# A change to a kernel

A Trainium2 kernel in raw Bass. Each change is traced through the code before it is run; then its result is given, and at the end why.

## The inputs

From the reference program:

~~~python
kernel_name = 'mk_gnn_resnorm_d1_gnn_r8_697fc6'
~~~

The reference program's inputs, by name, type and shape:

~~~text
x: float32 [6250, 256]
src: int32 [100000]
dst: int32 [100000]
L0_gnn_Wq: float32 [256, 256]
L0_gnn_bq: float32 [256]
L0_gnn_Wk: float32 [256, 256]
L0_gnn_bk: float32 [256]
L0_gnn_Wv: float32 [256, 256]
L0_gnn_bv: float32 [256]
L0_gnn_Wp: float32 [256, 256]
L0_gnn_bp: float32 [256]
L0_gnn_ln_g: float32 [256]
L0_gnn_ln_b: float32 [256]
L0_gnn_W1: float32 [1024, 256]
L0_gnn_b1: float32 [1024]
L0_gnn_W2: float32 [256, 1024]
L0_gnn_b2: float32 [256]
~~~

## The kernel

This version passes the check below. Parts that the changes do not touch are left out, as marked.

~~~python
import concourse.bass as bass
from concourse import mybir
from contextlib import ExitStack
P = 128
C, H = 256, 8
HD = C // H
HIDDEN = 4 * C
KC = C // P
FC = HIDDEN // P
ACC = C + H
KVW = 2 * C + H
TILES = 4
SLOTS = 8
HALF_TURN = SLOTS // 2
# ... lines 15 to 17 left out
PAIR_TILES = 2 * TILES
# ... lines 19 to 25 left out
ROOT_SHARE = float(C) ** -0.5
ROOT_STEPS = 3 + 3 + 5 + 1
NORM_STEPS = 2 + ROOT_STEPS
ROOT_MAGIC = float(0x5F3759DF)
NO_NODE = 1 << 20
SB = 2 * P
# ... lines 32 to 35 left out
CHECK_STEPS = 13
NODE_WEIGHTS_FROM = 16
BIAS_SPLIT = (14, 16, 18)
X_TILE = TILES - 1
# ... lines 40 to 52 stand in the diff
    PAIRS = BATCHES // 2
    TURNS = -(-(BATCHES + 3) // SLOTS)
    LOOPED = max(TURNS - 7, 0) // 2
    LOOP_FROM = 6 if LOOPED else TURNS - 1
    X_TURN = 2 if LOOPED else TURNS
    X_EARLY = X_FIRST + X_ODD
# ... lines 59 to 64 stand in the diff
    Q_UNITS = EARLY_Q + TURNS - 1
    Q_CHECKED = (PAIRS - 2) // 4
    ROWS = UNITS * SB
    KV_HALVES = sum(kv_halves(u) for u in range(UNITS))
    SUPERBLOCKS = -(-nodes // SB)
    FIRST_ROWS = nodes - (SUPERBLOCKS - 1) * SB
# ... lines 71 to 73 left out
def kv_halves(u):
    return 1 if u * SB + P >= NODES else 2
def x_turn(turn):
    return not isinstance(turn, int) or X_TURN <= turn < LOOP_FROM + 2 * LOOPED
def x_early(turn, i):
    p = 4 * turn + i // 2 if isinstance(turn, int) else X_ODD
    return X_FIRST + p if p < X_ODD else None
def x_tiles(turn, i):
    if not isinstance(turn, int):
        return (X_TILE,) if i == X_SLOT else ()
    return tuple(t for u, b, t in X_TILES if (u, b) == (turn, i))
def x_index(turn, i):
# ... lines 86 to 96 stand in the diff
    f32, f32r, i32 = mybir.dt.float32, mybir.dt.float32r, mybir.dt.int32
    ALU, ACT, AX = mybir.AluOpType, mybir.ActivationFunctionType, mybir.AxisListType
    kv_dram = nc.dram_tensor("kv_rows", [KV_HALVES * P, 2 * C], f32).ap()
    q_dram = nc.dram_tensor("q_rows", [Q_UNITS * SB, 2 * C], f32r).ap()
    q_rows_dram = q_dram.bitcast(f32)
    agg_dram = nc.dram_tensor("agg_rows", [ROWS, ACC], f32).ap()
    ctx, early = ExitStack(), ExitStack()
    with ctx:
        def sb(name, shape, dt=f32, stack=ctx):
            return stack.enter_context(nc.sbuf_tensor(name, shape, dt))
        def sem(name):
            return ctx.enter_context(nc.semaphore(name))
# ... lines 109 to 117 left out
        xq_sb = sb("xq_sb", [P, KC, SB])
# ... lines 119 to 125 left out
        b1_sb = sb("b1_sb", [P, FC])
        general_flag = sb("general_flag", [1, 1], i32)
        bases_sb = sb("bases_sb", [P, PAIRS + 1], i32)
        dloc = sb("dloc", [P, EDGE_COLS])
# ... lines 130 to 138 stand in the diff
        onehotT = sb("onehotT", [P, 4, 2 * P], f32r)
        onehot = sb("onehot", [P, 4, PAIR_TILES, WIN])
        qwin = sb("qwin", [P, 4, 2, C], f32r)
        acc_sb = sb("acc_sb", [P, 2, ACC])
# ... lines 143 to 155 left out
        hT = sb("hT", [P, KC, SB])
        hid = sb("hid", [P, FC, SB])
# ... lines 158 to 165 left out
        g_dst_sb = sb("g_dst_sb", [P, HALF], i32)
        g_dloc = sb("g_dloc", [P, HALF])
        bias_in = sb("bias_in", [1, 5 * C], f32, early)
        bias_lo = sb("bias_lo", [1, 5 * C], f32r, early)
        dst_sb = sb("dst_sb", [P, EDGE_COLS], i32, early)
        beyond = sb("beyond", [P, EDGE_COLS], f32, early)
        parts = sb("parts", [P, 3, PAIR_TILES + 1], f32, early)
        tile_start = sb("tile_start", [P, 2, TILES], f32, early)
        wkv_sb = sb("wkv_sb", [P, 2, KC, 2 * C], f32r, early)
        bkv_sb = sb("bkv_sb", [P, 2 * C], f32, early)
        xT_sb = sb("xT_sb", [P, X_SLOTS, KC, SB], f32, early)
        xT_parts = sb("xT_parts", [P, 2, 2, KC, SB], f32r, early)
        kv_out = sb("kv_out", [P, ST_SLOTS, 2, 2 * C], f32, early)
        early.close()
        kv = sb("kv", [P, SLOTS, TILES, KVW])
        prod = sb("prod", [P, 2, TILES * C])
        staged = sb("staged", [P, 2, ACC])
        clipped = sb("clipped", [P, 2, TILES * H])
        score = sb("score", [P, 2, TILES * H])
# ... lines 185 to 188 left out
        bank7 = ctx.enter_context(nc.psum_tensor("bank7", [P, 512], f32))
# ... lines 190 to 207 left out
        s_mm = sem("kv_projected")
# ... lines 209 to 226 left out
        s_kv = [sem(f"kv_in{t}") for t in range(SLOTS)]
        s_xsrc = sem("x_sources_in")
        s_xe = sem("early_x_rows_in")
        s_xg = sem("x_rows_in")
        s_xrow = sem("x_tile_copied")
        s_xkv = sem("x_kv_ready")
        s_xgT = sem("x_rows_transposed")
        s_xgTc = sem("x_columns_copied")
        s_xkvm = sem("x_rows_projected")
# ... lines 236 to 243 left out
        s_part = sem("tiles_summed")
# ... lines 245 to 308 left out
        def x_rows(k):
            if k >= X_EARLY:
                return xg[:, k - X_EARLY]
            return hid[:, k] if k < FC else z[:, k - FC]
        def exists(n, count):
            return 0 <= n < count if isinstance(n, int) else True
        def turns(eng, body):
            for turn in range(LOOP_FROM):
                body(turn, turn // 2, turn % 2)
            if LOOPED:
                with eng.Fori(LOOP_FROM // 2, LOOP_FROM // 2 + LOOPED) as r:
                    body(2 * r, r, 0)
                    body(2 * r + 1, r, 1)
            for turn in range(LOOP_FROM + 2 * LOOPED, TURNS):
                body(turn, turn // 2, turn % 2)
        def gathered(n):
            if not isinstance(n, int) or n < SLOTS:
                return TILES
            return sum((n // 2 * PAIR_TILES + 2 * t + n % 2) * P < EDGES for t in range(TILES))
        def moments_done(turn):
            return turn + max(turn - 2, 0) if isinstance(turn, int) else 2 * turn - 2
        def pairs_needed(s):
            return min(4 * s + 3, PAIRS) if isinstance(s, int) else 4 * s + 3
# ... lines 332 to 351 left out
        def gather_rows(rows, index):
            return nc.gpsimd.indirect_dma_start(
                out=rows, out_offset=None, in_=kv_dram,
                in_offset=bass.IndirectOffsetOnAxis(ap=index, axis=0))
# ... lines 356 to 369 left out
        def copy_wvT(bank=bank6):
            return nc.scalar.activation(wvT[:], bank[:], ACT.Copy)
# ... lines 372 to 401 left out
        def h_transposes():
            for k in range(KC):
                for a in range(2):
                    last = nc.tensor.transpose(bank7[:, k * SB + a * P:k * SB + (a + 1) * P],
                                               hn[:, a, k * P:(k + 1) * P], ident[:])
            return last
        def scale_hT():
            for k in range(KC):
                last = nc.scalar.activation(hT[:, k], bank7[:, k * SB:(k + 1) * SB], ACT.Identity,
                                            scale=lngb_sb[:, k, 0:1], bias=lngb_sb[:, k, 1:2])
            return last
        def ffn1_pair(pair, bank=bank7):
            for j in range(2):
                f = 2 * pair + j
                for k in range(KC):
                    last = nc.tensor.matmul(bank[:, j * SB:(j + 1) * SB],
# ... lines 418 to 420 left out
        def bias_pair(pair, bank=bank7):
            for j in range(2):
                f = 2 * pair + j
                last = nc.scalar.activation(hid[:, f], bank[:, j * SB:(j + 1) * SB], ACT.Identity,
# ... lines 425 to 444 left out
        def inverse_roots(tiles, step):
            y, v, half, r, t, shift = (root[:, tiles, c:c + 1] for c in range(6))
            step(nc.vector.tensor_scalar(v, mv[:, tiles, 1:2], EPS, None, ALU.add))
            step(nc.vector.tensor_scalar(half, v, -0.5, None, ALU.mult),
                 nc.vector.tensor_scalar(t.bitcast(i32), v.bitcast(i32), 1, None, ALU.logical_shift_right))
            step(nc.vector.tensor_scalar(y.bitcast(i32), t.bitcast(i32), -1.0, ROOT_MAGIC, ALU.mult, ALU.add))
# ... lines 451 to 469 left out
        def node_rows(s, dram, rows):
            if isinstance(s, int) and s == 0:
                return dram[0:FIRST_ROWS, :], rows[0:FIRST_ROWS, 0]
            return dram[bass.ds((s - 1) * SB + FIRST_ROWS, SB), :].rearrange("(a p) n -> p a n", p=P), rows[:]
# ... lines 474 to 484 left out
        def _(sp):
# ... lines 486 to 489 left out
            def load_unit(u):
# ... lines 491 to 493 left out
                sp.dma_start(xT_sb[:, u % X_SLOTS], xT[:, u * SB:(u + 1) * SB].rearrange("(k p) n -> p k n", p=P))\
# ... lines 495 to 508 left out
            def load_destination_rows(turn, t):
                cols = bass.ds(turn * (SLOTS * P) + t * (HALF_TURN * P), HALF_TURN * P)
# ... lines 511 to 520 left out
            sp.dma_start(x_src_sb[:], x_src).then_inc(s_xsrc, 16)
# ... lines 522 to 524 left out
            for u in range(UNITS):
                halves = kv_halves(u)
                sp.wait_ge(s_kvb, 2 * u + halves)
                sp.dma_start(kv_dram[u * SB:u * SB + halves * P, :].rearrange("(a p) n -> p a n", p=P),
# ... lines 529 to 542 left out
            def store_early_q(e):
                sp.wait_ge(s_qb, 2 * e + 2)
                sp.dma_start(q_rows_dram[e * SB:(e + 1) * SB, :].rearrange("(a p) n -> p a n", p=P),
                             unit_parts(early_q[e]))\
                    .then_inc(s_qst, 16)
            def first_q_windows():
                sp.wait_ge(s_qb, 2)
                for i in range(TILES):
# ... lines 551 to 553 left out
            def pair_base(p):
                sp.sem_inc(s_gate_sp, 1)
                return sp.value_load(bases_sb[0:1, bass.ds(p, 1)], min_val=0, max_val=NODES - 1)
            def load_q_windows(p, slot):
                if exists(p - 4, PAIRS):
                    sp.wait_ge(s_qe, 2 * p - 6)
                base = pair_base(p)
                for i in range(TILES):
                    sp.dma_start(row_parts(qwin[WIN * i:WIN * (i + 1), slot]),
                                 q_rows_dram[bass.ds(base + WINDOW_STARTS[i], WIN), :])\
                        .then_inc(s_qwin[slot], 16)
            def load_next_rows(turn, t):
# ... lines 566 to 574 stand in the diff
                    .then_inc(s_src[buffer], 16)
            def load_q_unit(turn):
                if exists(turn - 1, Q_UNITS - EARLY_Q):
                    sp.wait_ge(f_qm, 2 * turn - 1)
                    sp.sem_inc(s_gate_sp, 1)
                sp.dma_start(xq_sb[:], xT[:, bass.ds((turn + EARLY_Q) * SB, SB)].rearrange("(k p) n -> p k n", p=P))\
                    .then_inc(f_xq, 16)
            def store_q_unit(turn):
                sp.wait_ge(f_qb, 2 * turn + 2)
                sp.sem_inc(s_gate_sp, 1)
                sp.dma_start(q_rows_dram[bass.ds((turn + EARLY_Q) * SB, SB), :].rearrange("(a p) n -> p a n", p=P),
                             unit_parts(q_next[:]))\
                    .then_inc(f_qst, 16)
            def store_sums(p, slot):
                base = pair_base(p)
# ... lines 590 to 594 left out
                sp.dma_start(agg_dram[bass.ds(base, STORE_ROWS), :], acc_sb[FIRST_OUT:FIRST_OUT + STORE_ROWS, slot % 2])\
# ... lines 596 to 620 left out
            def edges(turn, r, parity):
                for i in range(SLOTS):
                    n = SLOTS * turn + i
                    done = 4 * turn + i // 2 - 2
                    if i == 0 and exists(turn - 1, Q_UNITS - EARLY_Q):
                        sp.wait_ge(f_qst, 16 * turn)
                    elif i == 0 and isinstance(turn, int) and turn > 0:
                        sp.wait_ge(f_qst, 16 * (Q_UNITS - EARLY_Q))
                    if i % 2 == 1 and exists(done, PAIRS):
                        store_sums(done, (i // 2 + 2) % 4)
                    if i % 2 == 0 and exists(4 * turn + i // 2 + 2, PAIRS):
                        load_q_windows(4 * turn + i // 2 + 2, (i // 2 + 2) % 4)
# ... lines 633 to 639 stand in the diff
                        load_q_unit(turn + 1)
                    if i == 1 and exists(turn - 4, SUPERBLOCKS):
                        store_nodes(turn - 4)
                    if i == 2 and exists(turn - 1, SUPERBLOCKS):
# ... lines 644 to 646 left out
                    if i == 5 and isinstance(turn, int) and turn == TURNS - 1:
# ... lines 648 to 660 left out
            for s in range(max(TURNS - 4, 0), SUPERBLOCKS - 1):
                store_nodes(s)
            for a in range(2):
                sp.wait_ge(f_out, SUPERBLOCKS + a)
                first = (last - 1) * SB + FIRST_ROWS + a * P
                sp.dma_start(out[first:first + P, :], y_out[:, a]).then_inc(f_st, 16)
            sp.wait_ge(f_st, 16 * (SUPERBLOCKS + 1))
            def general():
                sp.sem_inc(g_turn, 1)
                def window(w):
                    sp.wait_ge(g_turn, w * (HALVES * HALF) + 1)
                    sp.sem_inc(s_gate_sp, 1)
                    sp.dma_start(row_parts(qwin[:, 0]), q_rows_dram[bass.ds(w * P, P), :]).then_inc(g_q, 16)
                def group(n, g):
                    sp.wait_ge(g_turn, n * HALF + 1)
                    sp.sem_inc(s_gate_sp, 1)
                    sp.dma_start(src_sb[:, 0], edge_src[:, bass.ds(g * HALF, HALF)]).then_inc(g_src, 16)
                    sp.dma_start(g_dst_sb[:], edge_dst[:, bass.ds(g * HALF, HALF)]).then_inc(g_dst, 16)
                def store(w):
                    sp.wait_ge(g_turn, (w + 1) * (HALVES * HALF) + 1)
                    sp.sem_inc(s_gate_sp, 1)
                    sp.dma_start(agg_dram[bass.ds(w * P, P), :], acc_sb[:, 0]).then_inc(g_st, 16)
# ... lines 683 to 698 left out
        def _(pool):
# ... lines 700 to 702 left out
            nc.gpsimd.iota(iota_row[:], [[1, P]], base=0, channel_multiplier=0,
                           allow_small_or_imprecise_dtypes=True).then_inc(s_const, 1)
            nc.gpsimd.iota(iota_col[:], [[0, 1]], base=0, channel_multiplier=1,
                           allow_small_or_imprecise_dtypes=True).then_inc(s_const, 1)
            nc.gpsimd.memset(one_col[:], 1.0).then_inc(s_const, 1)
            nc.gpsimd.iota(node_ends[:], [[SB, CHECKED]], base=FIRST_ROWS, channel_multiplier=0,
                           allow_small_or_imprecise_dtypes=True).then_inc(s_const, 1)
            nc.gpsimd.iota(q_ends[:], [[SB, Q_CHECKED]], base=EARLY_Q * SB - STORE_ROWS, channel_multiplier=0,
                           allow_small_or_imprecise_dtypes=True).then_inc(s_const, 1)
            pool.wait_ge(s_const, 7)
            for i in range(TILES):
                if i:
                    pool.wait_ge(s_placer, i)
                nc.gpsimd.iota(place_row[WIN * i:WIN * (i + 1), :], [[0, 1]], base=WINDOW_STARTS[i],
                               channel_multiplier=1, allow_small_or_imprecise_dtypes=True).then_inc(s_placer, 1)
            nc.gpsimd.memset(one_rows[:].bitcast(f32), 1.0).then_inc(s_const, 1)
            pool.wait_ge(s_ident, 1)
            pool.wait_ge(s_placer, TILES)
# ... lines 721 to 728 stand in the diff
                    .then_inc(s_xe if k < X_EARLY else s_xg, 16)
            pool.wait_ge(s_chk, 8)
            pool.wait_ge(s_lo, 16)
            for t in range(min(ST_SLOTS, UNITS)):
                pool.wait_ge(s_kvst[t], 16 * (-(-(UNITS - t) // ST_SLOTS)))
            def edges(turn, r, parity):
                for i in range(SLOTS):
                    n = SLOTS * turn + i
                    buffer = 2 * parity + i // 4
                    if not exists(n, BATCHES):
# ... lines 739 to 745 stand in the diff
                            pool.sem_inc(s_gate_pool, 1)
                        if t == 2 and exists(n - SUM_LAG, BATCHES):
                            pool.wait_ge(s_part, n - SUM_LAG + 1)
                            pool.sem_inc(s_gate_pool, 1)
                        gather_rows(kv[:, i, t, 0:2 * C], src_sb[:, buffer, col:col + 1]).then_inc(s_kv[i], 16)
            turns(pool, edges)
            def general():
                def group(n, g):
                    pool.wait_ge(g_src, 16 * (n + 1))
                def tile(m, n, i):
                    pool.wait_ge(g_turn, m + 1)
                    pool.sem_inc(s_gate_pool, 1)
                    gather_rows(kv[:, 0, 0, 0:2 * C], src_sb[:, 0, i:i + 1]).then_inc(g_kv[i], 16)
# ... lines 759 to 761 left out
        def _(pe):
# ... lines 763 to 781 left out
            for u in range(UNITS):
                if u:
                    pe.wait_ge(s_xlo, u + 1)
                for a in range(kv_halves(u)):
# ... lines 786 to 788 left out
                    if n == 0:
                        first_rows(quad[:, 0, :]).then_inc(s_mm, 1)
# ... lines 791 to 794 left out
                    ) for k in range(KC)]).then_inc(s_mm, 1)
            def project_early_q(e):
                n = KV_HALVES + e
# ... lines 798 to 805 left out
            def subtract_early_q(e):
                pe.wait_ge(s_qb, 2 * e + 1)
                subtract_rounded(quad[:, (KV_HALVES + e) % 4], early_q[e]).then_inc(s_qm, 1)
# ... lines 809 to 813 left out
            def q_rows(n, slot, p, uses):
# ... lines 815 to 819 left out
                for part in range(2):
                    for i in range(TILES):
# ... lines 822 to 825 left out
            def sums(n, slot, p):
# ... lines 827 to 829 left out
                for i in range(TILES):
                    last = nc.tensor.matmul(bank4[WIN * i:WIN * (i + 1), 0:ACC],
                                            onehot[:, slot // 2, TILES * (slot % 2) + i, :], kv[:, slot, i, C:KVW],
                                            start=(slot % 2 == 0 and (i > 0 or not exists(p - 1, PAIRS))),
                                            stop=(slot % 2 == 1), skip_group_check=(i == 0))
                last.then_inc(s_part, 1)
# ... lines 836 to 845 left out
            def transpose_x(k, rows, bank=bank7, col=0):
                for j in range(KC):
                    last = nc.tensor.transpose(bank[:, col + j * P:col + (j + 1) * P], rows[:, j * P:(j + 1) * P], ident[:])
                last.then_inc(s_xgT, 1)
            def project_x(k, columns, bank=bank7):
                pe.wait_ge(s_xgTc, k + 1)
                bias_matmul(bank[:], BKV)
                for j in range(KC):
# ... lines 854 to 859 stand in the diff
                pe.wait_ge(s_lo, 16)
                pe.wait_ge(s_xq, EARLY_Q)
                project_early_q(0)
                pe.wait_ge(s_xe, 16 * X_EARLY)
                transpose_x(0, x_rows(0), bank7, 0)
                transpose_x(1, x_rows(1), bank7, SB)
# ... lines 866 to 870 left out
                project_x(0, hT[:, :, 0:P])
                subtract_early_q(1)
                pe.wait_ge(s_xgTc, X_FIRST)
                project_x(1, hT[:, :, P:SB], bank4)
                pe.wait_ge(s_kvb, KV_HALVES)
                pe.wait_ge(s_qb, 2 * EARLY_Q)
                q_rows(0, 0, 0, 1)
                pe.wait_ge(s_xkv, 1)
                project_x(2, xgT)
# ... lines 880 to 886 left out
            def project_out(s):
                pe.wait_ge(f_wvTc, s + 1)
                if isinstance(s, int) and s == 0:
# ... lines 890 to 896 left out
            def ffn1(s, pair):
                pe.wait_ge(f_hT, s + 1)
                if pair == 0 and isinstance(s, int) and s == 0:
# ... lines 900 to 903 left out
            def ffn2(s, part):
                if part == 0 and isinstance(s, int) and s == 0:
# ... lines 906 to 915 left out
            def edges(turn, r, parity):
                for i in range(SLOTS):
                    n = SLOTS * turn + i
                    if exists(n + 1, BATCHES):
                        q_rows(n + 1, (i + 1) % SLOTS, 4 * turn + (i + 1) // 2, turn + (i + 1) // SLOTS + 1)
# ... lines 921 to 935 stand in the diff
                early_x = x_early(turn, i)
                if early_x and i % 2 == 0:
                    pe.wait_ge(s_xkv, early_x)
                    transpose_x(early_x, x_rows(early_x))
                if early_x and i % 2 == 1:
                    project_x(early_x, xgT)
# ... lines 942 to 952 stand in the diff
                    pe.wait_ge(f_qb, 2 * turn + 1)
                    subtract_rounded(bank6, q_next).then_inc(f_qm, 1)
                if i == 3 and exists(turn - 1, SUPERBLOCKS):
                    transpose_wv(turn - 1)
                if i == 4 and exists(turn - 1, SUPERBLOCKS):
                    project_out(turn - 1)
                if i == 7 and not ends and exists(turn - 1, SUPERBLOCKS):
                    transpose_h(turn - 1)
                if i >= 5 and not ends and exists(turn - 2, SUPERBLOCKS):
                    ffn2(turn - 2, i - 5)
# ... lines 963 to 993 left out
            for a, bank in enumerate((bank5, bank6)):
                rows = bank[:, 0:C]
                bias_matmul(rows, B2)
                for f in range(FC):
                    if a == 0:
                        pe.wait_ge(f_tail, FC + f + 1)
                    done = nc.tensor.matmul(rows, hid[:, f, a * P:(a + 1) * P], w2_sb[:, f * C:(f + 1) * C],
                                            start=False, stop=(f == FC - 1))
                done.then_inc(f_f2, 1)
            def general():
                def tile(m, n, i):
# ... lines 1005 to 1011 left out
                    nc.tensor.matmul(bank5[:, 0:ACC], distance[:, 0:P], kv[:, 0, 0, C:KVW], start=True, stop=True)\
# ... lines 1013 to 1017 left out
                def nodes(s):
                    done = GENERAL_STEPS * s
                    pe.wait_ge(g_node, done + 3)
                    wv_transposes().then_inc(g_node, 1)
                    pe.wait_ge(g_node, done + 5)
                    out_projection().then_inc(g_node, 1)
                    done = done + 8 + NORM_STEPS + 1
                    pe.wait_ge(g_node, done)
                    h_transposes().then_inc(g_node, 1)
                    for pair in range(FC // 2):
                        pe.wait_ge(g_node, done + 2 + 2 * pair)
                        ffn1_pair(pair).then_inc(g_node, 1)
                    pe.wait_ge(g_node, done + 3 + FC)
# ... lines 1031 to 1034 left out
        def _(act):
            def x_high(u):
                act.wait_ge(s_x[u % X_SLOTS], 16 * (u // X_SLOTS + 1))
                if u >= 2:
                    act.wait_ge(s_mm, 2 * u - 2)
                nc.scalar.activation(xT_parts[:, u % 2, 0], xT_sb[:, u % X_SLOTS], ACT.Copy).then_inc(s_xhi, 1)
            def weight_high(t):
                act.wait_ge(s_w[t], 16)
                nc.scalar.activation(wkv_sb[:, 0, t], wqkv_in[:, t, C:3 * C], ACT.Copy).then_inc(s_whi, 1)
# ... lines 1044 to 1047 left out
            for u in range(1, UNITS):
                x_high(u)
                for e in range(EARLY_Q):
                    if u == min(e + 2, UNITS - 1):
                        nc.scalar.activation(early_x[e], xT_sb[:, e], ACT.Copy).then_inc(s_xq, 1)
                if u == min(BIAS_SPLIT[0], UNITS - 1):
                    act.wait_ge(s_rows, 16 * 3)
                    nc.scalar.activation(bias_rows[0:1], bias_in[:], ACT.Copy).then_inc(s_bias, 1)
            def transposed_onehots(p, slot, uses):
# ... lines 1057 to 1059 left out
                nc.scalar.activation(distance[:], dst_rows[:, slot // 2, slot % 2 * 2 * P:(slot % 2 + 1) * 2 * P],
                                     ACT.Abs, bias=minus_start[:, bass.ds(p, 1)]).then_inc(s_dist, 1)
# ... lines 1062 to 1065 left out
            def exponent(n, slot):
# ... lines 1067 to 1069 left out
                first = EX_COL + slot % 2 * TILES * H
                nc.scalar.activation(bank5[:, first:first + TILES * H], clipped[:, slot % 2], ACT.Exp, scale=SCALE)
                nc.scalar.activation(kv[:, slot, :, 2 * C:KVW],
                                     clipped[:, slot % 2].rearrange("p (i h) -> p i h", h=H),
                                     ACT.Exp, scale=SCALE).then_inc(s_exp, 1)
            def stage(p, slot):
                act.wait_ge(s_part, 2 * p + 2)
                if exists(p - 2, PAIRS):
                    act.wait_ge(s_mrg, p - 1)
                nc.scalar.activation(staged[:, slot % 2], bank4[:, 0:ACC], ACT.Copy).then_inc(s_stc, 1)
            def copy_sums(p, slot):
# ... lines 1081 to 1083 left out
                nc.scalar.activation(acc_sb[:, slot % 2], bank4[:, 0:ACC], ACT.Copy).then_inc(s_accc, 1)
            def select_carry(p, slot):
                nc.scalar.activation(place[:, slot % 2, 0:1], carry_all[:, bass.ds(p, 1)], ACT.Copy).then_inc(s_csel, 1)
            def copy_q(turn):
# ... lines 1088 to 1090 left out
                nc.scalar.activation(q_next[:, :, 0], q_of(bank6[:]), ACT.Copy).then_inc(f_qb, 1)
            def copy_q_rest(turn):
                act.wait_ge(f_qm, 2 * turn + 2)
                nc.scalar.activation(q_next[:, :, 1], q_of(bank6[:]), ACT.Copy).then_inc(f_qb, 1)
            def copy_x_rows(turn):
# ... lines 1096 to 1104 stand in the diff
                nc.scalar.activation(xgT[:].rearrange("p k n -> p (k n)"), bank7[:, 0:KC * P], ACT.Copy)\
                    .then_inc(s_xgTc, 1)
            def copy_x_kv(k, batch, tile, bank=bank7):
                turn, i = batch
                act.wait_ge(s_xkvm, k + 1)
                if exists(turn - 1, TURNS):
                    act.wait_ge(s_part, SLOTS * (turn - 1) + i + 1)
                nc.scalar.activation(kv[:, i, tile, 0:2 * C], bank[:], ACT.Copy).then_inc(s_xkv, 1)
            def early_q_part(e, part):
                act.wait_ge(s_qm, 2 * e + part + 1)
                nc.scalar.activation(early_q[e][:, :, part], q_of(quad[:, (KV_HALVES + e) % 4]), ACT.Copy)\
                    .then_inc(s_qb, 1)
            def first_x_columns():
                act.wait_ge(s_xgT, 2)
                nc.scalar.activation(hT[:].rearrange("p k (a n) -> p a k n", n=P),
                                     bank7[:].rearrange("p (a k n) -> p a k n", k=KC, n=P), ACT.Copy).then_inc(s_xgTc, 2)
            def third_x_columns():
                act.wait_ge(s_xgT, 3)
                nc.scalar.activation(xgT[:].rearrange("p k n -> p (k n)"), bank4[:, 0:KC * P], ACT.Copy)\
                    .then_inc(s_xgTc, 1)
            def first_x_tiles():
# ... lines 1126 to 1129 left out
                for k, (turn, i, tile) in enumerate(X_TILES[0:X_FIRST]):
                    copy_x_kv(k, (turn, i), tile, (bank7, bank4, bank7)[k])
            def row_moments(rows, first, steps):
                tiles = slice(first, first + 2)
                for a in range(2):
                    done = nc.scalar.activation(hn[:, a], rows[:, a], ACT.Copy,
                                                accum_out=row_sums[:, first + a:first + a + 1])
                done.then_inc(f_sum, 1)
                act.wait_ge(f_sum, steps + 1)
                nc.scalar.activation(mv[:, tiles, 0], row_sums[:, tiles], ACT.Copy, scale=1.0 / C)
                nc.scalar.activation(minus_mean[:, tiles], row_sums[:, tiles], ACT.Copy, scale=-ROOT_SHARE / C)\
                    .then_inc(f_sum, 1)
                act.wait_ge(f_sum, steps + 2)
                for a in range(2):
                    done = nc.scalar.activation(hn[:, a], rows[:, a], ACT.Square, scale=ROOT_SHARE,
                                                bias=minus_mean[:, first + a:first + a + 1],
                                                accum_out=mv[:, first + a, 1:2])
                done.then_inc(f_mom, 1)
# ... lines 1148 to 1178 left out
            def gelu(s, fs=range(FC)):
                act.wait_ge(f_ev, 4 * s + 4)
                done = gelu_hidden(fs)
                if fs.stop == FC:
                    done.then_inc(f_gelu, 1)
            def last_gelus(s):
                act.wait_ge(f_f2, s)
                for f in range(FC):
# ... lines 1187 to 1199 stand in the diff
                    copy_q_rest(turn)
                if i + 4 == X_SLOT and x_turn(turn):
                    copy_x_rows(turn)
# ... lines 1203 to 1209 stand in the diff
                    copy_wv(turn - 1)
                if i == 4 and not ends and exists(turn - 2, SUPERBLOCKS):
                    gelu(turn - 2)
                if i == 1 and not ends and exists(turn - 3, SUPERBLOCKS):
                    z_moments(turn)
                if i == 5 and not ends and exists(turn - 1, SUPERBLOCKS):
                    x2_moments(turn)
                if i == 7 and not ends and exists(turn - 1, SUPERBLOCKS):
                    scale_h(turn - 1)
                if i == 7 and exists(turn - 3, SUPERBLOCKS):
                    norm_out(turn - 1)
            def edges(turn, r, parity):
                for i in range(SLOTS):
                    n = SLOTS * turn + i
                    if exists(n - 1, BATCHES):
                        exponent(n - 1, (i - 1) % SLOTS)
                    done = 4 * turn + i // 2 - 2
                    if i % 2 == 0 and exists(done, PAIRS):
                        copy_sums(done, (i // 2 + 2) % 4)
                    if i % 2 == 0 and exists(done + 1, PAIRS):
# ... lines 1230 to 1236 stand in the diff
                        gelu(SUPERBLOCKS - 3, range(FC // 2, FC))
                    if i % 2 == 0 and exists(4 * turn + i // 2 + 2, PAIRS):
                        transposed_onehots(4 * turn + i // 2 + 2, (i // 2 + 2) % 4, turn + i // 4 + 1)
# ... lines 1240 to 1242 left out
            nc.scalar.activation(minus_ident[:], ident[:], ACT.Copy, scale=-1.0)
# ... lines 1244 to 1247 left out
            nc.scalar.activation(bank5[:, IOTA_COL:IOTA_COL + WIN], iota_row[:, 0:WIN], ACT.Copy).then_inc(s_iota, 1)
# ... lines 1249 to 1272 left out
            def general():
                def tile(m, n, i):
                    act.wait_ge(g_ohT, m + 1)
                    nc.scalar.activation(onehotT[:, 0, 0:P], bank4[:, 0:P], ACT.Copy).then_inc(g_ohTc, 1)
                    act.wait_ge(g_clip, m + 1)
                    nc.scalar.activation(kv[:, 0, 0, 2 * C:KVW], clipped[:, 0, 0:H], ACT.Exp, scale=SCALE)\
                        .then_inc(g_exp, 1)
                general_tiles(act, tile=tile)
                def nodes(s):
                    done = GENERAL_STEPS * s
                    act.wait_ge(g_node, done + 4)
                    copy_wvT().then_inc(g_node, 1)
                    done = done + 8 + NORM_STEPS + 1
                    act.wait_ge(g_node, done + 1)
                    scale_hT().then_inc(g_node, 1)
                    for pair in range(FC // 2):
                        act.wait_ge(g_node, done + 3 + 2 * pair)
                        bias_pair(pair).then_inc(g_node, 1)
                    act.wait_ge(g_node, done + 2 + FC)
# ... lines 1292 to 1295 left out
        def _(dve):
# ... lines 1297 to 1300 left out
            def add_biases(u):
                for a in range(kv_halves(u)):
                    n = 2 * u + a
                    dve.wait_ge(s_mm, n + 1)
# ... lines 1305 to 1320 left out
            def copy_last_pair(kind, values):
                for odd in range(2):
                    full = (LAST_TILES + 1 - odd) // 2
                    cols = slice(TILES * odd, TILES * odd + full)
                    if full:
                        done = nc.vector.tensor_copy(parts[:, kind, cols],
                                                     values[:, last_pair + cols.start:last_pair + cols.stop])
                if REST and LAST_TILES < PAIR_TILES:
                    c = TILES * (LAST_TILES % 2) + LAST_TILES // 2
                    done = nc.vector.tensor_copy(parts[0:REST, kind, c:c + 1],
                                                 values[0:REST, last_pair + c:last_pair + c + 1])
                return done
            def check_step(k):
# ... lines 1334 to 1338 left out
                if k == 1:
                    dve.wait_ge(s_dloc, 1)
                    dve.wait_ge(s_placer, TILES)
                    for i in range(TILES):
                        nc.vector.memset(tile_start[:, :, i], float(WINDOW_STARTS[i])).then_inc(s_tstart, 1)
                    dve.wait_ge(s_tstart, TILES)
# ... lines 1345 to 1373 left out
                if k == 11:
                    dve.wait_ge(s_chk, 2)
                    for kind, values, op in kinds:
                        done = nc.vector.tensor_reduce(margins[:, (0, 2, 1)[kind]:(0, 2, 1)[kind] + 1], parts[:, kind],
                                                       AX.X, op)
                    done.then_inc(s_chk, 3)
# ... lines 1380 to 1425 left out
            def onehots(p, slot):
                if exists(p - 1, PAIRS):
                    dve.wait_ge(s_exp, 2 * p - 1)
                if exists(p - 4, PAIRS):
                    dve.wait_ge(s_part, 2 * p - 6)
                nc.vector.tensor_tensor(onehot[:, slot],
                                        dloc[:, bass.ds(p * PAIR_TILES, PAIR_TILES)].unsqueeze(2)
                                        .broadcast_to([P, PAIR_TILES, WIN]),
# ... lines 1434 to 1443 stand in the diff
                nc.vector.tensor_tensor(prod[:, slot % 2].rearrange("p (i c) -> p i c", c=C), kv[:, slot, :, 0:C],
                                        quad[:, :, 0:C], ALU.mult).then_inc(s_prod, 1)
            def scores(n, slot):
                dve.wait_ge(s_prod, n + 1)
# ... lines 1448 to 1457 left out
            def weight(n, slot):
                dve.wait_ge(s_exp, n + 1)
                first = EX_COL + slot % 2 * TILES * H
                nc.vector.tensor_tensor(kv[:, slot, :, C:2 * C].rearrange("p i (h d) -> p i h d", d=HD),
                                        kv[:, slot, :, C:2 * C].rearrange("p i (h d) -> p i h d", d=HD),
                                        bank5[:, first:first + TILES * H].rearrange("p (i h) -> p i h", h=H)
                                        .unsqueeze(3).broadcast_to([P, TILES, H, HD]),
# ... lines 1465 to 1521 left out
            def node_steps(turn, i):
                ends = isinstance(turn, int) and turn == TURNS - 1
                if i == 1 and exists(turn - 2, SUPERBLOCKS):
                    residual_twice(turn - 2)
                if i == 3 and exists(turn - 1, SUPERBLOCKS):
                    normalise(turn - 1)
                if i == 5 and exists(turn - 1, SUPERBLOCKS):
                    residual(turn - 1)
                if i == 5 and ends:
                    norm_moments(turn - 1)
                if i == 6 and exists(turn - 1, SUPERBLOCKS):
                    if not ends:
                        dve.wait_ge(f_mom, moments_done(turn))
                    norm_roots(turn - 1)
            def edges(turn, r, parity):
                for i in range(SLOTS):
                    n = SLOTS * turn + i
# ... lines 1539 to 1545 stand in the diff
                        weight(n - 2, (i - 2) % SLOTS)
                    if i != 5:
                        node_steps(turn, i)
                    if exists(n, BATCHES):
                        scores(n, i)
                    if i == 5:
                        node_steps(turn, i)
# ... lines 1553 to 1577 left out
            def general():
# ... lines 1579 to 1595 left out
                def tile(m, n, i):
# ... lines 1597 to 1600 left out
                    nc.vector.tensor_tensor(prod[:, 0, 0:C], kv[:, 0, 0, 0:C], quad[:, 0, 0:C], ALU.mult)\
# ... lines 1602 to 1609 left out
                    nc.vector.tensor_tensor(kv[:, 0, 0, C:2 * C].rearrange("p (h d) -> p h d", d=HD),
                                            kv[:, 0, 0, C:2 * C].rearrange("p (h d) -> p h d", d=HD),
                                            kv[:, 0, 0, 2 * C:KVW].unsqueeze(2).broadcast_to([P, H, HD]),
# ... lines 1613 to 1648 left out
def kernel(**inputs):
# ... lines 1650 to 1655 left out
    fill = EDGE_COLS * P - EDGES
    src = np.concatenate([a["src"], np.zeros(fill, a["src"].dtype)])
    dst = np.concatenate([a["dst"], np.full(fill, NO_NODE, a["dst"].dtype)])
    order = np.arange(EDGE_COLS).reshape(PAIRS, TILES, 2).transpose(0, 2, 1).reshape(-1)
    tiles_dst = dst.reshape(EDGE_COLS, P)[order]
    rows_dst = np.full((TURNS * SLOTS, TILES, P), NO_NODE, dst.dtype)
    rows_dst[:BATCHES] = tiles_dst.reshape(BATCHES, TILES, P)
    firsts = np.minimum(np.arange(PAIRS) * PAIR_TILES * P, EDGES - 1)
    bases = np.concatenate([np.zeros(1, dst.dtype), dst[firsts[1:]], np.full(1, NODES - 1, dst.dtype)])
# ... lines 1665 to 1671 stand in the diff
        "b_rows": np.concatenate([a[p + "bp"], a[p + "b2"], a[p + "bk"], a[p + "bv"], a[p + "bq"]])[None],
        "ln_gb": np.stack([a[p + "ln_g"], a[p + "ln_b"]], axis=1).reshape(KC, P, 2).transpose(1, 0, 2),
        "w1T": a[p + "W1"].T, "b1": a[p + "b1"].reshape(FC, P).T,
        "w2T": a[p + "W2"].T,
        "edge_src": np.concatenate([src.reshape(EDGE_COLS, P)[order].T, np.zeros((P, 4 * HALF), src.dtype)], axis=1),
        "edge_dst": tiles_dst.T,
        "edge_dstT": np.repeat(rows_dst.transpose(1, 0, 2).reshape(TILES, -1), WIN, axis=0),
# ... lines 1679 to 1689 left out
~~~

## The check

Each version is built for the chip and then run in the instruction-level simulator with its race detector on. The run must end, and the outputs must be finite and agree with the reference within bounds. A version can fail by a data race, a semaphore race, a deadlock, NaN or inf, wrong values, a read of memory that it has not written, or a refusal by the build. The simulator fills memory that was never written with NaN and refuses most reads of bytes that still belong to an earlier tile. The race detector takes semaphore waits and drains, with what follows from them, as order. Queue order serves between TensorE's matmuls and transposes, except in the row-tile case below; on another engine it does not order a compute instruction's write after an earlier compute instruction's read, whatever the distance. It also counts as data races, when nothing orders them, two engines on one PSUM bank and 32-partition quadrant, reads included; two matmuls from different row tiles of one tiling mode into one bank and quadrant; and two Pool instructions in which different Q7 cores both read or both write the same 16 partitions, the cores being counted from each operand's start partition. A wait on an engine's compute instruction covers its earlier compute instructions. Most reads of SBUF or PSUM bytes last written under another tensor's name are refused, padding included.

## Change 1, to the kernel above

~~~diff
--- before.py
+++ after.py
@@ -40,13 +40,14 @@
 X_FIRST = 3
 X_ODD = 7
 X_SLOT = 7
+SECOND_SLOT = 6
 EX_COL = 0
 IOTA_COL = 2 * TILES * H
 GENERAL_STEPS = 15 + FC + 2 * NORM_STEPS
 def configure(nodes, edges):
     global NODES, EDGES, BATCHES, PAIRS, TURNS, HALVES, EDGE_COLS, FULL_TILES, REST
     global UNITS, ROWS, SUPERBLOCKS, FIRST_ROWS, WINDOWS, CHECKED, Q_UNITS, Q_CHECKED, LAST_TILES
-    global KV_HALVES, LOOPED, LOOP_FROM, X_TURN, X_TILES, X_EARLY
+    global KV_HALVES, LOOPED, LOOP_FROM, X_TURN, X_TILES, X_EARLY, X_SECOND, X_ROWS
     NODES, EDGES = nodes, edges
     HALVES = -(-edges // (P * HALF))
     BATCHES = HALVES * HALF // TILES
@@ -59,6 +60,8 @@
     X_TILES = [(0, 0, 3), (0, 1, 2), (0, 1, 3)]
     X_TILES += [divmod(2 * p + 5, SLOTS) + (X_TILE,) for p in range(X_ODD)]
     X_TILES += [(turn, X_SLOT, X_TILE) for turn in range(TURNS) if x_turn(turn)]
+    X_SECOND = [(turn, SECOND_SLOT, X_TILE) for turn in range(TURNS) if second_x(turn, turn % 2)]
+    X_ROWS = len(X_TILES) + len(X_SECOND)
     EDGE_COLS = BATCHES * TILES
     FULL_TILES, REST = divmod(edges, P)
     UNITS = max(-(-(nodes + STORE_ROWS) // SB), EARLY_Q)
@@ -86,11 +89,19 @@
     if not isinstance(turn, int):
         return turn + (x_index(LOOP_FROM, i) - LOOP_FROM)
     return max(k for k, (u, b, t) in enumerate(X_TILES) if (u, b) == (turn, i))
-def kv_done(turn, i):
+def second_x(turn, parity):
+    return parity == 1 and x_turn(turn)
+def second_tiles(turn, i, parity):
+    return 1 if i == SECOND_SLOT and second_x(turn, parity) else 0
+def x_count(turn, r):
+    return x_index(turn, X_SLOT) + (r - 1 if not isinstance(r, int) or r else 0)
+def kv_done(turn, i, r, parity):
     if isinstance(turn, int):
-        return sum(16 * (TILES - len(x_tiles(u, i))) for u in range(turn + 1))
-    each = 16 * (TILES - len(x_tiles(turn, i)))
-    return turn * each + (kv_done(LOOP_FROM, i) - LOOP_FROM * each)
+        return sum(16 * (TILES - len(x_tiles(u, i)) - second_tiles(u, i, u % 2)) for u in range(turn + 1))
+    even = 16 * (TILES - len(x_tiles(turn, i)))
+    both = 2 * even - 16 * second_tiles(turn, i, 1)
+    base = kv_done(LOOP_FROM, i, LOOP_FROM // 2, 0) - LOOP_FROM // 2 * both
+    return r * both + (base + parity * (both - even))
 configure(6250, 100000)
 def gnn_program(nc, xT, x, x_src, w_qkvT, b_kv, wpT, b_rows, ln_gb, w1T, b1, w2T, edge_src, edge_dst, edge_dstT,
                 bases, out):
@@ -130,9 +141,11 @@
         carry_all = sb("carry_all", [P, PAIRS])
         margins = sb("margins", [P, 6])
         least = sb("least", [1, 4])
-        xg = sb("xg", [P, max(len(X_TILES) - X_EARLY, 1), C])
+        xg = sb("xg", [P, max(X_ROWS - X_EARLY, 1), C])
         xgT = sb("xgT", [P, KC, P])
-        x_src_sb = sb("x_src_sb", [P, len(X_TILES)], i32)
+        second_rows = sb("second_rows", [P, C])
+        second_columns = sb("second_columns", [P, KC, P])
+        x_src_sb = sb("x_src_sb", [P, X_ROWS], i32)
         src_sb = sb("src_sb", [P, 4, HALF], i32)
         dst_rows = sb("dst_rows", [P, 2, HALF_TURN * P], i32)
         distance = sb("distance", [P, 2 * P])
@@ -566,9 +579,9 @@
                 sp.wait_ge(s_ohT, 4 * turn + 2 * t + 2)
                 sp.sem_inc(s_gate_sp, 1)
                 load_destination_rows(turn + 1, t)
-            def load_sources(turn, parity, t):
+            def load_sources(turn, r, parity, t):
                 for b in range(4):
-                    sp.wait_ge(s_kv[4 * t + b], kv_done(turn, 4 * t + b))
+                    sp.wait_ge(s_kv[4 * t + b], kv_done(turn, 4 * t + b, r, parity))
                     sp.sem_inc(s_gate_sp, 1)
                 buffer = 2 * parity + t
                 sp.dma_start(src_sb[:, buffer], edge_src[:, bass.ds((2 * turn + (4 + t)) * HALF, HALF)])\
@@ -633,7 +646,7 @@
                     if i % 4 == 0 and exists(turn + 1, TURNS):
                         load_next_rows(turn, i // 4)
                     if i % 4 == 3 and (not isinstance(turn, int) or 2 * turn + 4 + i // 4 < HALVES):
-                        load_sources(turn, parity, i // 4)
+                        load_sources(turn, r, parity, i // 4)
                     if i == 4 and exists(turn, Q_UNITS - EARLY_Q):
                         store_q_unit(turn)
                     if i == 4 and exists(turn + 1, Q_UNITS - EARLY_Q):
@@ -721,8 +734,8 @@
             nc.gpsimd.affine_select(out=ident[:], in_=ident[:], compare_op=ALU.not_equal, fill=1.0,
                                     base=0, pattern=[[-1, P]], channel_multiplier=1).then_inc(s_const, 1)
             pool.wait_ge(s_xsrc, 16)
-            for k in range(len(X_TILES)):
-                pool.wait_ge(s_mm, min(4 + 14 * k // 9, KV_HALVES))
+            for k in range(X_ROWS):
+                pool.wait_ge(s_mm, min(4 + 14 * k // 13, KV_HALVES))
                 nc.gpsimd.indirect_dma_start(
                     out=x_rows(k), out_offset=None, in_=x,
                     in_offset=bass.IndirectOffsetOnAxis(ap=x_src_sb[:, k:k + 1], axis=0))\
@@ -739,7 +752,7 @@
                         continue
                     if i % 4 == 0:
                         pool.wait_ge(s_src[buffer], 16 * (r + 1))
-                    for t in range(gathered(n) - len(x_tiles(turn, i))):
+                    for t in range(gathered(n) - len(x_tiles(turn, i)) - second_tiles(turn, i, parity)):
                         col = (i % 4) * TILES + t
                         if t == 0 and exists(n - Q_LAG, BATCHES):
                             pool.wait_ge(s_qe, n - Q_LAG + 1)
@@ -854,6 +867,11 @@
                     last = nc.tensor.matmul(bank[:], columns[:, j], wqkv_in[:, j, C:3 * C], start=False,
                                             stop=(j == KC - 1))
                 last.then_inc(s_xkvm, 1)
+            def transpose_second(turn, r):
+                pe.wait_ge(s_xrow, x_count(turn, r) + 2 - X_EARLY)
+                transpose_x(None, second_rows, bank7, SB)
+            def project_second(turn, r):
+                project_x(x_count(turn, r) + 1, second_columns)
             def first_rows_of_edges():
                 pe.wait_ge(s_w[KC], 16)
                 pe.wait_ge(s_bias, 2)
@@ -921,15 +939,21 @@
                     if i % 2 == 0 and exists(4 * turn + i // 2 - 2, PAIRS):
                         merge(4 * turn + i // 2 - 2, (i // 2 + 2) % 4)
                     if i != 5:
-                        node_steps(turn, i)
+                        node_steps(turn, i, r)
+                    if i + 3 == X_SLOT and second_x(turn, parity):
+                        transpose_second(turn, r)
                     if exists(n - 2, BATCHES):
                         sums(n - 2, (i - 2) % SLOTS, 4 * turn + (i - 2) // 2)
+                    if i + 3 == X_SLOT and second_x(turn, parity):
+                        project_second(turn, r)
+                    if i + 2 == X_SLOT and second_x(turn, parity):
+                        pe.wait_ge(s_xkv, x_count(turn, r) + 1)
                     if i == 5:
-                        node_steps(turn, i)
+                        node_steps(turn, i, r)
             def last_ffn1(s, pair, bank):
                 pe.wait_ge(f_hT, s + 1)
                 ffn1_pair(pair, quad[:, bank]).then_inc(f_f1, 1)
-            def node_steps(turn, i):
+            def node_steps(turn, i, r):
                 ends = isinstance(turn, int) and turn == TURNS - 1
                 if i <= 3 and exists(turn - 2, SUPERBLOCKS):
                     ffn1(turn - 2, i)
@@ -942,11 +966,11 @@
                 if i + 3 == X_SLOT and x_turn(turn):
                     if exists(turn - 2, SUPERBLOCKS):
                         pe.wait_ge(f_ev, 4 * (turn - 1))
-                    k = x_index(turn, X_SLOT)
-                    pe.wait_ge(s_xrow, k - X_EARLY + 1)
+                    k = x_count(turn, r)
+                    pe.wait_ge(s_xrow, k + (1 - X_EARLY))
                     transpose_x(k, distance)
                 if i + 2 == X_SLOT and x_turn(turn):
-                    project_x(x_index(turn, X_SLOT), xgT)
+                    project_x(x_count(turn, r), xgT)
                 if i == 1 and exists(turn, Q_UNITS - EARLY_Q):
                     project_q(turn)
                 if i == 2 and exists(turn, Q_UNITS - EARLY_Q):
@@ -1096,9 +1120,21 @@
                 k = x_index(turn, X_SLOT)
                 act.wait_ge(s_ohT, 4 * turn + 4)
                 if isinstance(turn, int) and turn == X_TURN:
-                    act.wait_ge(s_xg, 16 * (len(X_TILES) - X_EARLY))
+                    act.wait_ge(s_xg, 16 * (X_ROWS - X_EARLY))
                 nc.scalar.activation(distance[:], xg[:, bass.ds(k - X_EARLY, 1), :].rearrange("p k n -> p (k n)"),
                                      ACT.Copy).then_inc(s_xrow, 1)
+            def copy_second_rows(turn, r):
+                act.wait_ge(s_xgT, x_count(turn, r))
+                nc.scalar.activation(second_rows[:], xg[:, bass.ds(r + (len(X_TILES) - X_EARLY - 1), 1), :]
+                                     .rearrange("p k n -> p (k n)"), ACT.Copy).then_inc(s_xrow, 1)
+            def copy_second_columns(turn, r):
+                act.wait_ge(s_xgT, x_count(turn, r) + 2)
+                nc.scalar.activation(second_columns[:].rearrange("p k n -> p (k n)"), bank7[:, SB:SB + KC * P], ACT.Copy)\
+                    .then_inc(s_xgTc, 1)
+            def copy_second_kv(turn, r):
+                act.wait_ge(s_xkvm, x_count(turn, r) + 1)
+                act.wait_ge(s_part, SLOTS * (turn - 1) + SECOND_SLOT + 1)
+                nc.scalar.activation(kv[:, SECOND_SLOT, X_TILE, 0:2 * C], bank7[:], ACT.Copy).then_inc(s_xkv, 1)
             def copy_x_columns(k):
                 act.wait_ge(s_xgT, k + 1)
                 act.wait_ge(s_xkvm, k)
@@ -1187,13 +1223,13 @@
                     act.wait_ge(f_f1, 4 * s + f // 2 + 1)
                     nc.scalar.activation(hid[:, f], quad[:, (2, 3, 0, 1)[f // 2], f % 2 * SB:(f % 2 + 1) * SB],
                                          ACT.Gelu, bias=b1_sb[:, f:f + 1]).then_inc(f_tail, 1)
-            def node_steps(turn, i):
+            def node_steps(turn, i, r, parity):
                 ends = isinstance(turn, int) and turn == TURNS - 1
                 early_x = x_early(turn, i)
                 if early_x and i % 2 == 1:
                     copy_x_kv(early_x, X_TILES[early_x][0:2], X_TILE)
                 if i + 1 == X_SLOT and x_turn(turn):
-                    copy_x_kv(x_index(turn, X_SLOT), (turn, X_SLOT), X_TILE)
+                    copy_x_kv(x_count(turn, r) + second_tiles(turn, SECOND_SLOT, parity), (turn, X_SLOT), X_TILE)
                 if i == 2 and exists(turn, Q_UNITS - EARLY_Q):
                     copy_q(turn)
                 if i == 3 and exists(turn, Q_UNITS - EARLY_Q):
@@ -1203,7 +1239,7 @@
                 if early_x and i % 2 == 0:
                     copy_x_columns(early_x)
                 if i + 3 == X_SLOT and x_turn(turn):
-                    copy_x_columns(x_index(turn, X_SLOT))
+                    copy_x_columns(x_count(turn, r))
                 if i <= 3 and exists(turn - 2, SUPERBLOCKS):
                     ffn1_bias(turn - 2, i)
                 if i == 3 and exists(turn - 1, SUPERBLOCKS):
@@ -1230,7 +1266,13 @@
                         select_carry(done + 1, (i // 2 + 3) % 4)
                     if isinstance(turn, int) and n == BATCHES:
                         gelu(SUPERBLOCKS - 3, range(FC // 2))
-                    node_steps(turn, i)
+                    if i + 2 == X_SLOT and second_x(turn, parity):
+                        copy_second_kv(turn, r)
+                    node_steps(turn, i, r, parity)
+                    if i + 4 == X_SLOT and second_x(turn, parity):
+                        copy_second_rows(turn, r)
+                    if i + 3 == X_SLOT and second_x(turn, parity):
+                        copy_second_columns(turn, r)
                     if i % 2 == 1 and exists(done + 1, PAIRS):
                         stage(done + 1, (i // 2 + 3) % 4)
                     if isinstance(turn, int) and n == BATCHES + 1:
@@ -1434,10 +1476,14 @@
                                         bank5[:, IOTA_COL:IOTA_COL + WIN].unsqueeze(1)
                                         .broadcast_to([P, PAIR_TILES, WIN]),
                                         ALU.is_equal)
-            def products(n, slot, turn):
-                dve.wait_ge(s_kv[slot], kv_done(turn, slot) - 16 * (TILES - gathered(n)))
+            def products(n, slot, turn, r, parity):
+                dve.wait_ge(s_kv[slot], kv_done(turn, slot, r, parity) - 16 * (TILES - gathered(n)))
                 if x_tiles(turn, slot):
-                    dve.wait_ge(s_xkv, x_index(turn, slot) + 1)
+                    early = isinstance(turn, int) and turn < X_TURN
+                    done = x_index(turn, slot) if early else x_count(turn, r) + second_tiles(turn, SECOND_SLOT, parity)
+                    dve.wait_ge(s_xkv, done + 1)
+                if second_tiles(turn, slot, parity):
+                    dve.wait_ge(s_xkv, x_count(turn, r) + 1)
                 dve.wait_ge(s_qe, n + 1)
                 if exists(n - 2, BATCHES):
                     dve.wait_ge(s_score, n - 1)
@@ -1539,7 +1585,7 @@
                     if exists(n - 1, BATCHES):
                         clip(n - 1, (i - 1) % SLOTS)
                     if exists(n, BATCHES):
-                        products(n, i, turn)
+                        products(n, i, turn, r, parity)
                     if i % 2 == 0 and exists(4 * turn + i // 2, PAIRS):
                         onehots(4 * turn + i // 2, i // 2)
                     if exists(n - 2, BATCHES):
@@ -1665,7 +1711,7 @@
     arrays = {
         "xT": np.concatenate([x.T, np.zeros((C, (Q_UNITS + 1) * SB - NODES), x.dtype)], axis=1),
         "x": x,
-        "x_src": src.reshape(EDGE_COLS, P)[order][[(SLOTS * turn + i) * TILES + t for turn, i, t in X_TILES]].T,
+        "x_src": src.reshape(EDGE_COLS, P)[order][[(SLOTS * turn + i) * TILES + t for turn, i, t in X_TILES + X_SECOND]].T,
         "w_qkvT": np.concatenate([a[p + "Wq"], a[p + "Wk"], a[p + "Wv"]], axis=0).T,
         "b_kv": np.concatenate([a[p + "bk"], a[p + "bv"]])[None],
         "wpT": a[p + "Wp"].T,
~~~

### Trace

1. The diff, hunk by hunk.
 - Constants and `configure`: `SECOND_SLOT = 6`, `X_SECOND`, `X_ROWS`.
 - Index helpers: `second_x`, `second_tiles`, `x_count`, and a new `kv_done(turn, i, r, parity)`.
 - SBUF: `xg` and `x_src_sb` grow, `second_rows` and `second_columns` are new.
 - SP: `load_sources` passes `r` and `parity` (`s_kv`).
 - Pool: 43 x-row gathers with a new `s_mm` pace, and one gather fewer for slot 6 in odd x turns.
 - PE: `transpose_second` into bank7 columns 256 to 511, `project_second` into bank7, a wait on `s_xkv`, and new indices for the first x tile.
 - ACT: `copy_second_rows`, `copy_second_columns`, `copy_second_kv`, new indices, and a larger `s_xg` total.
 - DVE: `products` waits on new `s_kv` and `s_xkv` values.
 - Host: `x_src` gets the `X_SECOND` tiles.

2. Sizes. HALF is 16, from `col = (i % 4) * TILES + t`. Then HALVES = ceil(100000/2048) = 49, BATCHES = 196, PAIRS = 98, TURNS = ceil(199/8) = 25, LOOPED = 9, LOOP_FROM = 6 and X_TURN = 2. `x_turn` holds for turns 2 to 23. X_TILES has 3 + 7 + 22 = 32 entries, X_EARLY = 10, X_SECOND has turns 3, 5, ..., 23 = 11 entries, and X_ROWS = 43.

3. Does `x_count` number the tiles correctly? `x_index(t, 7)` is t + 8. Turn 2 gives 10. Turn 3 gives 11, with its second tile 12. Turn 4 gives 12 + 1 = 13. Turn 5 gives 14, second 15. Turn 6 (r = 3) gives 14 + 2 = 16. Turn 23 (r = 11) gives 31 + 10 = 41, second 42. This closes at 43 tiles.

4. Does `kv_done` agree in the loop for slot 6? `even` is 64 and `both` is 128 - 16 = 112. The base is the value at turn 6 minus 3 * 112, so turn 2r gives value(6) + (r - 3) * 112. Parity 1 adds 48, which is the three gathers Pool issues: `gathered(n) - len(x_tiles(turn, i)) - second_tiles(turn, i, parity)`. For slot 7 `both` is 96 and parity adds 48. Turn 24 uses the integer sum, and batch 195 has 3 real tiles, handled by `gathered`. The counts match.

5. Are the right rows fetched? Gather k, from k = 10 on, writes `xg[:, k - 10]`. Seconds are k = 32 to 42, so xg indices 22 to 32. `copy_second_rows` reads index `r + (32 - 10 - 1)` = r + 21, which is 22 for r = 1 and 32 for r = 11. The array has 33 entries. First tiles still read `x_index - X_EARLY`, 0 to 21. `s_xg` is awaited at 16 * 33, the full total, on ACT before the first use at turn 2. The tile skipped by Pool is t = 3, and ACT writes `kv[:, SECOND_SLOT, X_TILE, 0:2 * C]`, also tile 3.

6. Semaphore values in turn 3, where x_count = 11. ACT at i = 3 raises `s_xrow` to 2 (`copy_x_rows`) and then to 3 (`copy_second_rows`, after `s_xgT` >= 11). PE waits `s_xrow` >= 11 + 1 - 10 = 2 for the first transpose and 11 + 2 - 10 = 3 for the second. `s_xgT` reaches 12, then 13. `s_xgTc` reaches 12, then 13. The second tile is projected first: `project_x(12, second_columns)` waits `s_xgTc` >= 13, and `s_xkvm` becomes 12. `copy_second_kv` waits 12, and `s_xkv` becomes 12. PE waits `s_xkv` >= 12 at i = 5, then `project_x(11, xgT)` makes `s_xkvm` 13, and `copy_x_kv(12, ...)` waits 13. DVE waits 12 for slot 6 and 13 for slot 7. Each increment has one producer in one order.

7. Can these waits form a cycle? ACT issues `copy_second_columns` at i = 4 before `copy_second_kv` at i = 5. PE issues both transposes before `project_second`, with `sums(n - 2)` between them. DVE's `weight(n - 2)` at i = 4 sits behind `products` for slot 4, which has no x tile in this turn. No cycle appears in the printed waits.

8. Buffer reuse. `second_rows` is rewritten at turn 5 after `s_xgT` >= 14, which covers the transpose numbered 13 of turn 3 and more. `second_columns` is rewritten after `s_xgT` >= 16, which on the in-order PE stream comes after turn 3's `project_second`. `distance` is rewritten by `transposed_onehots` at i = 4, after `copy_x_columns` has waited for the first transpose. `kv` slot 6 is guarded by `s_part` >= 8 * (turn - 1) + 7.

9. Bank7 in turn 3, i = 4. PE issues `transpose_x(k, distance)`, which writes bank7 columns 0 to 255 and raises `s_xgT` to 12. After the rest of `node_steps`, `transpose_second` runs `transpose_x(None, second_rows, bank7, SB)` into columns 256 to 511. ACT's `copy_x_columns(11)` waits `act.wait_ge(s_xgT, k + 1)`, that is 12, and `act.wait_ge(s_xkvm, k)`, that is 11. It then reads `bank7[:, 0:KC * P]`. The question is whether that read is ordered against the second transpose.

10. From ACT to PE: before the second transpose PE waits only `s_xrow` >= 3. That increment comes from `copy_second_rows` at ACT i = 3, which ACT issues before `copy_x_columns` at i = 4. It says nothing about the copy's read. The copy's completion is announced by `s_xgTc`, and PE first waits on that in `project_second`, after the second transpose. `project_out(turn - 1)`, between the transposes, waits `f_wvTc`, raised by the copy of wvT at ACT i = 3, again earlier. Lines 890 to 896 of it are left out, but nothing printed there waits on `s_xgTc`.

11. From PE to ACT: the first column copy needs `s_xgT` 12, while the second transpose raises it to 13. ACT can therefore start reading while PE writes. The columns are disjoint, but the bank and all four quadrants are the same. The Trainium skill's PSUM page says that a TensorE write and a ScalarE read on one bank and 32-partition quadrant collide even at different columns, and that guarding must be by bank and quadrant. The check counts such a pair as a data race.

12. The early path differs: `transpose_x(0, ...)` and `transpose_x(1, ..., bank7, SB)` are followed by `first_x_columns`, which waits `s_xgT` >= 2 before reading the bank. The new code instead copies the first half after only one of the two transposes.

13. Remaining places. `project_second` waits for both column copies before overwriting bank7, and the extra `s_xkv` wait protects it from `project_x`. Growth is 11 KiB for `xg`, 1 KiB each for `second_rows` and `second_columns`, and 44 bytes for `x_src_sb`. The SBUF total cannot be formed from the printed lines. The pool pace reaches `4 + 14 * 42 // 13` = 49, and `min` caps it at KV_HALVES.

14. Weighing. The numbering, gather counts and reuse waits hold. The fault is the unordered pair on bank7, present from turn 3 in every odd x turn: PE's second transpose writes the bank while ACT's copy of the first transpose's columns may be reading it. The forecast is a data race reported as a PSUM bank conflict, with wrong values not needed for it to show. A lack of SBUF space would come earlier, but no printed line supports it.

Verdict before the run: it fails with a data race (chance of passing: 6 in 100).

### Result

The version deadlocked.

~~~text
DeadlockException: Deadlock detected!
simulate(): machine quiescent with 25 timeline(s) still parked — deadlock:
  core 0 I-3355: parked on SemWait { wait: SyncWait { sync_type: semaphore, id: 175, ant_name: Some("q_rows_ready"), wait_mode: sem_ge_imm, wait_value: Some(19), wait_reg: None }, receive_overhead_ns: 8 }
  core 0 I-5109: parked on SemWait { wait: SyncWait { sync_type: semaphore, id: 176, ant_name: Some("prod_ready"), wait_mode: sem_ge_imm, wait_value: Some(18), wait_reg: None }, receive_overhead_ns: 29 }
  core 0 I-7505: parked on SemWait { wait: SyncWait { sync_type: semaphore, id: 180, ant_name: Some("weighted_ready"), wait_mode: sem_ge_imm, wait_value: Some(16), wait_reg: None }, receive_overhead_ns: 8 }
[cut]
~~~

## Trying a fix

The printed part of the cut message parks waits for `prod_ready` 18, `weighted_ready` 16 and `q_rows_ready` 19. They likely belong to `q_rows(18)`, `exponent(16)` and a Pool gather, whose wait lines are left out. All need DVE past `products(17)`. Batch 17 is (turn 2, slot 1), entry 9 of `X_TILES`, and needs `s_xkv` 10. The new line `early = isinstance(turn, int) and turn < X_TURN` is false at turn 2, so `x_count(2, 1)` gives 10 and DVE waits for 11. That copy stands at ACT i = 6, beyond these waits. A repair can choose the number by slot; no other printed wait confuses the two kinds. Steps 9 to 11 also hold: `transpose_second` can get a wait on `s_xgTc`, placed before its bank7 writes.

~~~diff
--- before.py
+++ after.py
@@ -870,4 +870,5 @@
             def transpose_second(turn, r):
                 pe.wait_ge(s_xrow, x_count(turn, r) + 2 - X_EARLY)
+                pe.wait_ge(s_xgTc, x_count(turn, r) + 1)
                 transpose_x(None, second_rows, bank7, SB)
             def project_second(turn, r):
@@ -1480,5 +1481,5 @@
                 dve.wait_ge(s_kv[slot], kv_done(turn, slot, r, parity) - 16 * (TILES - gathered(n)))
                 if x_tiles(turn, slot):
-                    early = isinstance(turn, int) and turn < X_TURN
+                    early = slot != X_SLOT or (isinstance(turn, int) and turn < X_TURN)
                     done = x_index(turn, slot) if early else x_count(turn, r) + second_tiles(turn, SECOND_SLOT, parity)
                     dve.wait_ge(s_xkv, done + 1)
~~~

Batch 17 now waits for 10, raised by the last early tile in turn 1, while slot 7 keeps its new count. In turn 3 PE waits for `s_xgTc` 12 before the second transpose; ACT reaches that copy from work PE issued earlier, without `sums(n - 2)`, so no cycle appears. No memory is added. The remaining risk is a race or wait in left-out lines that the deadlock hid, chiefly around bank7 and the longer looped PE stream. Chance of passing: 80 in 100.

The patched version passed the check.

The run confirms that the two edits together pass, but not on a chip, where the patched version was not run. The slot test cures the deadlock. Not every wait line named before the patch is left out: the Pool gather's wait, `pool.wait_ge(s_qe, n - Q_LAG + 1)`, is printed. The value of `Q_LAG` and the line that ties `s_qe` to a name in the message are left out, so the match of that entry stays likely only. The bank7 wait is not proven by itself; the code supports it. It gives up the overlap of the second transpose with the first column copy. No part of the change is lost.

## Why change 1 failed

The deciding rule comes from the code: with in-order engine streams, a wait must not count an increment that lies behind its own result. Before the change, `x_index(turn, slot) + 1` looked each tile up by turn and slot, so an early entry in turn 2 kept its own number. A chip would hang too, since the circle is in the program; the Trainium skill's page on debugging hangs lists unsatisfiable semaphore waits as a cause.

The trace in hindsight. Step 6 holds for turn 3, but it tested `s_xkv` only there ("DVE waits 12 for slot 6 and 13 for slot 7"). Step 7 is false where it closes with "No cycle appears": the printed wait in `products(17)` closes one through ACT's later copy. No step listed the early entries (0,5), (0,7), (1,1), (1,3), (1,5), (1,7), (2,1). The last falls in X_TURN itself, and `if x_tiles(turn, slot)` admits it. Comparing the old and the new expression on each tile would have shown the difference.

Steps 9 to 11 describe a real second hazard by the code, from turn 3 on. The failing run stopped in turn 2, so it never reached that, and no run reported it. In the patched version `transpose_second` waits for `s_xgTc` at `x_count(turn, r) + 1`, so the second transpose follows the first column copy. Step 14 ranked this hazard first without tracing turn 2, and its forecast of a data race was wrong.

To carry over. When a wait index is replaced by a new count under a turn threshold, evaluate the old and new value for every (turn, slot) that enters the branch, above all the leftover early entries in the first turn of the new regime. A later hazard is not the first failure until the earlier turns have been traced.
